# Causal linear attention, then a sign-weight gated feed-forward layer

A Trainium2 kernel in raw Bass for eight cores, and a series of changes to it. Each change is traced through the code, then its result is given.

The kernel projects 4 token tiles for each of 4 groups through a six-slot `wbuf` ring, runs a chunked causal linear-attention scan, applies the output projection and a layer norm, and quantises the rows into `xq`. The feed-forward part takes the signs of its weights, stages them in DRAM through the gpsimd engine, and multiplies in seven block products per step `n`, with a second layer norm at the end. Each engine runs its own program in order, and counting semaphores order everything between engines: `t_` for tensor, `v_` for vector, `a_` for scalar, `g_` for gpsimd and `s_` for DMA. While the tensor engine projects, the scalar engine signs weight strips between its evacuations and the gpsimd engine combines pairs of strips in `unit`. The `xq` rows of blocks 8 to 15 leave through the `xqs` buffers into `sxq` and are reloaded for the second feed-forward pass.

## The inputs

The reference program's inputs, by name, type and shape, before any split over the cores:

~~~text
L0_attn_hidden_states: float32 [8, 2048, 2048]
L0_attn_Wq: float32 [2048, 2048]
L0_attn_Wk: float32 [2048, 2048]
L0_attn_Wv: float32 [2048, 2048]
L0_attn_Wb: float32 [2048, 2048]
L0_attn_Wo: float32 [2048, 2048]
L0_ffn_W_g: float32 [8192, 2048]
L0_ffn_W_u: float32 [8192, 2048]
L0_ffn_W_d: float32 [2048, 8192]
~~~

## The kernel

This version passes the check below. Parts that the changes do not touch are left out, as marked.

~~~python
import contextlib
import numpy as np
import concourse.bass as bass
import concourse.mybir as mybir
from concourse.bass_utils import run_bass_kernel_spmd
F32 = mybir.dt.float32
BF16 = mybir.dt.bfloat16
F16 = mybir.dt.float16
FP8 = mybir.dt.float8e4
AF = mybir.ActivationFunctionType
ALU = mybir.AluOpType
AX = mybir.AxisListType
S = 2048
D = 2048
FH = 8192
NG = 4
NT = 4
NM = NG * NT
NB = S // 128
NDC = D // 128
NE = 8
NSTRIP = 192
NUNIT = NSTRIP // 2
NSA = 76
NRING = 3
LN_EPS = 1e-5
RMS_EPS = 1e-8
MAGIC = 12582912.0
# ... lines 29 to 34 left out
W_SLOT_OF_ACC = (4, 5, 0, 1)
def build():
    nc = bass.Bass("TRN2", target_bir_lowering=False, dynamic_dma_scratch_size=4096)
    def dram(name, shape, dt, kind="Internal"):
        return nc.dram_tensor(name, shape, dt, kind=kind).ap()
# ... lines 40 to 48 left out
    sh = dram("sh", [S, D], F32)
    sxq = dram("sxq", [4, 128, 4 * 1024], F16)
    sis = dram("sis", [S], F32)
    w8g = dram("w8g", [64, 128, 7 * 512], BF16)
    w8d = dram("w8d", [32, 128, 4 * 512], BF16)
    stack = contextlib.ExitStack()
    with stack:
        def at(name, cols, dt, offset):
            return nc.alloc_sbuf_tensor_at(name, [128, cols], dt, offset=offset)
        def sem(name):
            return stack.enter_context(nc.semaphore(name))
# ... lines 60 to 78 left out
        xqt = [at(f"xqt_{i}", 2048, BF16, F0 + 24576 + i * 4096) for i in range(2)]
        xqs = [at(f"xqs_{i}", 2048, F16, C0 + 28672 + i * 4096) for i in range(2)] + [
            at(f"xqs_{i}", 2048, F16, B0 + i * 4096) for i in range(2, 4)]
        xq = [[at(f"xq_{k}{n}", 4096, F16, A0 + (2 + k) * 16384 + n * 8192) for n in range(2)]
# ... lines 83 to 90 left out
        wd_w = [at(f"wd_{i}", 4096, FP8, B0 + 16384 + i * 4096) for i in range(4)]
        p1_sb = at("p1", 512, F32, C0 + 8192)
        u2_sb = at("u2", 512, F32, C0 + 10240)
        u3_sb = at("u3", 512, F32, C0 + 12288)
# ... lines 95 to 97 left out
        quad_out = ((0, 0), (1, 1), (1, 0), (0, 1))
        pb = [stack.enter_context(nc.psum_tensor(f"pb{i}", [128, 512], F32)) for i in range(4)]
        ps_att, ps_o, ps_st = pb[0], pb[1], pb[2]
        pr = [stack.enter_context(nc.psum_tensor(f"pr{i}", [128, 512], F32)) for i in range(4)]
        banks = pb + pr
        s_const = sem("const_in")
        s_x = [sem(f"x_in{i}") for i in range(2)]
        s_xr = [sem(f"x_back{i}") for i in range(2)]
        s_xsp = [sem(f"x_spilled{i}") for i in range(2)]
        s_w = [sem(f"w_in{i}") for i in range(6)]
        s_w0 = [sem(f"w_first{i}") for i in range(4)]
        s_ost = sem("o_out")
        s_ot = [sem(f"o_in{i}") for i in range(2)]
        s_xin = [sem(f"xrow_in{i}") for i in range(2)]
        s_h = [sem(f"h_out{i}") for i in range(2)]
        s_xqs = [sem(f"xq_out{i}") for i in range(4)]
        s_xqr = [sem(f"xq_in{i}") for i in range(2)]
        s_is = sem("is_out")
        s_isb = sem("is_in")
        s_si = [sem(f"strip_in{i}") for i in range(2)]
        s_so = [sem(f"strip_out{i}") for i in range(2)]
        s_gu = [sem(f"gu_in{i}") for i in range(NRING)]
        s_wd = [sem(f"wd_in{i}") for i in range(4)]
        s_acc = [sem(f"acc_in{i}") for i in range(8)]
        s_y = [sem(f"y_out{i}") for i in range(8)]
        t_proj = sem("proj_mm")
        t_kt = sem("k_transposed")
        t_att = sem("att_mm")
        t_o = sem("o_mm")
        t_st = sem("state_mm")
        t_wo = sem("wo_mm")
        t_tr = sem("xq_transposed")
        t_gu = sem("gu_product")
        t_d = sem("down_mm")
        v_set = sem("consts_set")
# ... lines 133 to 144 left out
        v_t = sem("xq_sums")
        v_u2 = sem("u2_done")
        v_u3 = sem("u3_done")
        v_c22 = sem("c22_taken")
# ... lines 149 to 161 left out
        a_xq = sem("xq_tok")
        a_p1 = sem("p1_copied")
        a_silu = sem("silu_done")
        a_sd3 = sem("ln2_sd")
        a_y = sem("y_done")
        g_s = [sem(f"signs_summed{i}") for i in range(4)]
        def n_proj(m, w, j):
            return (m * 4 + w) * 4 + j + 1
        def n_state(s):
            return s - s // 16 + 1
        def n_consumed(i):
            return n_proj((i // 4) * NT + NT - 1, i % 4, 3)
        def n_w(i):
            return 64 * (i // 6 + (1 if i % 6 else 0))
        def ffn_bank(is_u, k):
            return banks[(0 if is_u else 4) + k]
        def down_bank(tb, dg):
            return banks[(0 if tb % 2 else 4) + dg]
        def i_xqs(b):
            return b % 2 + (2 if b >= 12 else 0)
        def strips_due(m, i):
            return min(NSA, ((m - 1) * 12 + i + 1) * NSA // 166)
        def wo_slot(dg):
            return (16 + dg) % 6
        def gpsimd_program(e):
            def load_x(m):
                if m >= 2:
                    e.wait_ge(t_proj, 16 * (m - 1))
                    e.wait_ge(s_xsp[m % 2], 16)
                for c in range(4):
                    cs = slice(c * 2048, (c + 1) * 2048)
                    e.dma_start(xt[m % 2][:, cs], xt_h[m][:, cs]).then_inc(s_x[m % 2], 16)
            def load_w(i):
                if i >= 6:
                    e.wait_ge(t_proj, n_consumed(i - 6))
                for c in range(4):
                    cs = slice(c * 2048, (c + 1) * 2048)
                    e.dma_start(wbuf[i % 6][:, cs], wa_h[i][:, cs],
                                ).then_inc(s_w[i % 6] if i else s_w0[c], 16)
            def unit(n):
                s = s8[n % 2]
                ei, r = n // 12, n % 12
                e.wait_ge(a_sg, 2 * n + 2)
                if r >= 8:
                    e.dma_start(w8d[ei * 4 + r - 8], s[:, 0:4096].bitcast(BF16),
                                ).then_inc(s_so[n % 2], 16)
                    return
                a11, a21, a12, a22, s1, s2, s4 = (s[:, i * 1024:(i + 1) * 1024] for i in range(7))
                done = ei * 8 + r + 1
                e.tensor_tensor(s1, a21, a22, op=ALU.add, saturate=False).then_inc(g_s[0], 1)
                e.wait_ge(g_s[0], done)
                e.tensor_tensor(s2, s1, a11, op=ALU.subtract, saturate=False).then_inc(g_s[1], 1)
                e.tensor_tensor(a21, a11, a21, op=ALU.subtract, saturate=False).then_inc(g_s[2], 1)
                e.wait_ge(g_s[1], done)
                e.tensor_tensor(s4, a12, s2, op=ALU.subtract, saturate=False).then_inc(g_s[3], 1)
                e.wait_ge(g_s[2], done)
                e.wait_ge(g_s[3], done)
                e.dma_start(w8g[ei * 8 + r], s[:, :].bitcast(BF16)).then_inc(s_so[n % 2], 16)
            load_x(0)
            for i in range(4):
                load_w(i)
                if i == 0:
                    e.dma_start(mask[:, :], mask_h[:, :]).then_inc(s_const, 16)
                    e.dma_start(ident[:, :], ident_h[:, :]).then_inc(s_const, 16)
            load_x(1)
            load_x(2)
            units = 0
            for m in range(1, NM):
                for w in range(4):
                    while units < strips_due(m, min(w * 4 + 3, 11)) // 2:
                        unit(units)
                        units += 1
                    if m % 4 == 3 and w and m + w + 2 < 20:
                        load_w(m + w + 2)
                    elif m % 4 == 0 and w == 0:
                        load_w(m + 5)
                if m == 1:
                    load_x(3)
                    load_w(4)
                    load_w(5)
            for n in range(units, NUNIT):
                unit(n)
        def sync_program(e):
            def store_o(m):
                g, t = m // NT, m % NT
                e.wait_ge(v_o, 4 * (m + 1))
                e.dma_start(so[t][:, g * 2048:(g + 1) * 2048], ost[:, :]).then_inc(s_ost, 16)
            def load_o(t):
                if t < 2:
                    e.wait_ge(t_proj, 16 * (NM - 1 + t))
                else:
                    e.wait_ge(t_wo, 16 * (t - 1))
                e.wait_ge(s_ost, 16 * (13 + t))
                e.dma_start(ot[t % 2][:, :], so[t]).then_inc(s_ot[t % 2], 16)
            def load_xin(b):
                if b >= 2:
                    e.wait_ge(s_h[b % 2], 16 * (b // 2))
                    e.wait_ge(a_z, b - 1)
                else:
                    e.wait_ge(a_sg, NSA)
                e.dma_start(xin[b % 2][:, :], x_h[b * 128:(b + 1) * 128, :]).then_inc(s_xin[b % 2], 16)
            def store_h(b):
                e.wait_ge(a_h, b + 1)
                e.dma_start(sh[b * 128:(b + 1) * 128, :], xin[b % 2][:, :]).then_inc(s_h[b % 2], 16)
            def store_xq(b):
                e.wait_ge(v_tr, 2 * (b + 1))
                cs = slice((b % 4) * 1024, (b % 4 + 1) * 1024)
                for k in range(2):
                    e.dma_start(sxq[k * 2 + b // 4 - 2][:, cs], xqs[i_xqs(b)][:, k * 1024:(k + 1) * 1024],
                                ).then_inc(s_xqs[i_xqs(b)], 16)
            def share_is(ps):
                e.wait_ge(v_is, 8 * (ps + 1))
                with nc.allow_non_contiguous_dma(reason="1024 scales"):
                    e.dma_start(sis[ps * 1024:(ps + 1) * 1024].rearrange("(b p) -> p b", p=128),
                                iscol[:, ps * 8:(ps + 1) * 8]).then_inc(s_is, 16)
                e.wait_ge(s_is, 16 * (ps + 1))
                if ps:
                    e.wait_ge(v_g, 128)
                e.dma_start(isbc[:, :], sis[ps * 1024:(ps + 1) * 1024].partition_broadcast(128),
                            ).then_inc(s_isb, 16)
            def load_gu(n):
                if n >= NRING:
                    e.wait_ge(t_gu, 7 * (n - NRING + 1))
                elif n == NRING - 1:
                    for i in range(2):
                        e.wait_ge(s_xqs[i], 64)
                else:
                    e.wait_ge(t_o, 4 * NM)
                    e.wait_ge(s_ost, 16 * NM)
                u = n // 8 * 12 + n % 8
                if n < 64:
                    e.wait_ge(s_so[u % 2], 16 * (u // 2 + 1))
                e.dma_start(gu_w[n % NRING][:, :].bitcast(BF16), w8g[n % 64]).then_inc(s_gu[n % NRING], 16)
            def load_wd(qq):
                for dg in range(4):
                    if qq:
                        e.wait_ge(t_d, 32 * qq)
                    else:
                        e.wait_ge(t_wo, 4 * NB)
                    if qq < NE:
                        u = qq * 12 + 8 + dg
                        e.wait_ge(s_so[u % 2], 16 * (u // 2 + 1))
                    e.dma_start(wd_w[dg][:, :].bitcast(BF16), w8d[qq % NE * 4 + dg]).then_inc(s_wd[dg], 16)
            def store_y(ps, tb):
                e.wait_ge(a_y, ps * 8 + tb + 1)
                row = (ps * 8 + tb) * 128
                e.dma_start(y_h[row:row + 128, :], acc[tb][:, :]).then_inc(s_y[tb], 16)
            def load_acc(ps, tb):
                b = ps * 8 + tb
                if ps == 0:
                    e.wait_ge(t_wo, 4 * NB)
                    e.wait_ge(s_h[b % 2], 16 * (b // 2 + 1))
                else:
                    e.wait_ge(s_y[tb], 16)
                e.dma_start(acc[tb][:, :], sh[b * 128:(b + 1) * 128, :]).then_inc(s_acc[tb], 16)
# ... lines 317 to 333 left out
            for b in range(NB):
                if b == 2:
                    store_o(NM - 1)
                if b in (4, 8):
                    load_o(b // 4 + 1)
                store_h(b)
                if b + 2 < NB:
                    load_xin(b + 2)
                if b == 9:
                    share_is(0)
                if b >= 11:
                    store_xq(b - 3)
                if b == 10:
                    load_gu(0)
                    load_gu(1)
                if b == 15:
                    load_gu(2)
            for b in (13, 14, 15):
                store_xq(b)
            for ps in range(2):
                for q in range(NE):
                    qq = ps * NE + q
                    for i in range(8):
                        n = qq * 8 + i + NRING
                        if n < 128:
                            load_gu(n)
                        if i == 2:
                            load_wd(qq)
                        if qq == 0:
                            load_acc(0, i)
                        if qq == NE and i >= 2:
                            store_y(0, i - 2)
                        if qq == NE and i >= 3:
                            load_acc(1, i - 3)
                    if qq == NE:
                        store_y(0, 6)
                        load_acc(1, 5)
                        store_y(0, 7)
                        load_acc(1, 6)
                        load_acc(1, 7)
                    if qq == NE - 1:
                        e.wait_ge(t_gu, 7 * 64)
                        for i in range(4):
                            e.wait_ge(s_xqs[i], 64)
                        for k in range(2):
                            for i in range(2):
                                e.dma_start(xq[i][k][:, :], sxq[i * 2 + k]).then_inc(s_xqr[i], 16)
                        share_is(1)
            for tb in range(8):
                store_y(1, tb)
            for tb in range(8):
                e.wait_ge(s_y[tb], 32)
        def scalar_program(e):
            def load_strip(i):
                if i < NSTRIP:
                    e.dma_start(strip_f[i % 2][:, :], wf_h[i]).then_inc(s_si[i % 2], 16)
            def sign_strip(i):
                n, half = i // 2, i % 2
                s = s8[n % 2]
                e.wait_ge(s_si[half], 16 * (n + 1))
                if n >= 2:
                    e.wait_ge(s_so[n % 2], 16 * (n // 2))
                if i == NSA + 2:
                    e.wait_ge(t_tr, 2 * NB)
                if n % 12 < 8:
                    out = s[:, 0:4096].rearrange("p (a c) -> p a c", a=2)[
                        :, :, half * 1024:(half + 1) * 1024]
                    src = strip_f[half][:, :].rearrange("p (a c) -> p a c", a=2)
                else:
                    out = s[:, half * 2048:(half + 1) * 2048]
                    src = strip_f[half][:, :]
                e.activation(out, src, AF.Sign, saturate=False).then_inc(a_sg, 1)
                if i + 2 < NSTRIP and i + 2 != NSA and i + 2 != NSA + 1:
                    e.wait_ge(a_sg, i + 1)
                    load_strip(i + 2)
            def copy_p1(n):
                e.wait_ge(t_gu, 7 * n + 1)
                if n:
                    e.wait_ge(v_u2, n)
                e.activation(p1_sb[:, :], ffn_bank(n % 2, 0)[:, :], AF.Identity).then_inc(a_p1, 1)
            strips = 0
            for m in range(NM):
                par = m % 2
                for w in range(3):
                    for j in range(4):
                        bank = pr[j]
                        cs = slice(j * 512, (j + 1) * 512)
                        e.wait_ge(t_proj, n_proj(m, w, j))
                        if w == 0:
                            e.activation(q_sb[par][:, cs], bank[:, :], AF.Identity).then_inc(a_q, 1)
                        elif w == 1:
                            e.activation(k_sb[par][:, cs], bank[:, :], AF.Identity).then_inc(a_k, 1)
                        else:
                            e.activation(u_sb[par][:, cs], bank[:, :], AF.Sigmoid).then_inc(a_b, 1)
                        if m:
                            while strips < strips_due(m, w * 4 + j):
# ... lines 430 to 433 left out
                    load_strip(1)
            for b in range(NB):
                par = b % 2
                c = 40 * par
                e.wait_ge(v_set, 1)
                e.wait_ge(v_var, b + 1)
                e.activation(stats[:, c + 26:c + 27], stats[:, c + 25:c + 26], AF.Sqrt,
                             bias=stats[:, 88:89]).then_inc(a_sd, 1)
                e.wait_ge(v_nmr, b + 1)
                e.activation(xin[par][:, :], xin[par][:, :], AF.Identity,
                             bias=stats[:, c + 28:c + 29], scale=stats[:, c + 27:c + 28],
                             ).then_inc(a_h, 1)
                e.wait_ge(v_vr2, b + 1)
                e.activation(stats[:, c + 30:c + 31], stats[:, c + 29:c + 30], AF.Sqrt,
                             bias=stats[:, 89:90]).then_inc(a_sd2, 1)
                if b == NB - 1:
                    copy_p1(0)
                e.wait_ge(v_sc, b + 1)
                if b:
                    e.wait_ge(a_xq, b)
                else:
                    for i in range(2):
                        e.wait_ge(s_so[i], 16 * (NSA // 4))
                e.activation(zb[:, :], xin[par][:, :], AF.Identity,
                             bias=stats[:, 90:91], scale=stats[:, c + 33:c + 34],
                             ).then_inc(a_z, 1)
                e.wait_ge(a_z, b + 1)
                if b >= 2:
                    e.wait_ge(t_tr, 2 * (b - 1))
                e.activation(xqt[par][:, :], zb[:, :], AF.Identity,
                             bias=stats[:, 91:92]).then_inc(a_xq, 1)
            def ln2_sd(n):
                c = 40 * (n % 2)
                e.wait_ge(v_var2, n + 1)
                e.activation(stats[:, c + 26:c + 27], stats[:, c + 25:c + 26],
                             AF.Sqrt, bias=stats[:, 88:89]).then_inc(a_sd3, 1)
            def ln2_y(n):
                c = 40 * (n % 2)
                e.wait_ge(v_nmr2, n + 1)
                e.activation(acc[n % 8][:, :], acc[n % 8][:, :], AF.Identity,
                             bias=stats[:, c + 28:c + 29],
                             scale=stats[:, c + 27:c + 28]).then_inc(a_y, 1)
            for i in range(2):
                e.wait_ge(s_h[i], 16 * (NB // 2))
                load_strip(NSA + i)
            for qq in range(2 * NE):
                for i in range(8):
                    n, pair, is_u = qq * 8 + i, qq * 4 + i // 2, i % 2
                    if n:
                        copy_p1(n)
                    late = [t for t in range(8) if qq == NE and i and max(t - 1, 0) == i - 1]
                    for tb in late:
                        ln2_sd(tb)
                    if not is_u:
                        for k in range(4):
                            fb, th = quad_out[k]
                            fc = (i // 2) * 2 + fb
                            e.wait_ge(v_g, pair * 4 + k + 1)
                            if qq and i == 0 and k == 0:
                                e.wait_ge(t_d, 32 * qq)
                            if n in (4, 6) and k == 0:
                                e.wait_ge(s_xqs[n // 2], 64)
                            e.activation(p_sb[:, fc * 1024 + th * 512:fc * 1024 + (th + 1) * 512],
                                         ffn_bank(0, k)[:, :], AF.Silu).then_inc(a_silu, 1)
                            if qq and k == 0 and strips < NSTRIP:
                                sign_strip(strips)
                                strips += 1
                    else:
                        for k in range(2 if i == 7 else 1):
                            if qq and strips < NSTRIP:
                                sign_strip(strips)
                                strips += 1
                    for tb in late:
                        ln2_y(tb)
                for tb in range(8):
                    if strips < NSTRIP:
                        e.wait_ge(t_d, qq * 32 + tb * 4 + 1)
# ... lines 511 to 515 left out
        def tensor_program(e):
            def proj(m, w, j):
                g, par = m // NT, m % 2
                blk = g * 4 + w
                if j == 0:
                    if blk:
                        e.wait_ge(s_w[blk % 6], n_w(blk))
                    if w == 0 and m < NT:
                        e.wait_ge(s_x[par], 64 * (m // 2 + 1))
                    elif w == 0:
                        e.wait_ge(s_xr[par], 16 * (m // 2 - 1))
                if m == 0 and w == 0:
                    e.wait_ge(s_w0[j], 16)
                if w:
                    e.wait_ge((a_q, a_k, a_b)[w - 1], m * 4 + j + 1)
                elif m:
                    e.wait_ge(v_u, (m - 1) * 4 + j + 1)
                for dc in range(NDC):
                    if w < 2:
                        mm = e.matmul(pr[j][:, :],
                                      wbuf[blk % 6][:, j * 2048 + dc * 128:j * 2048 + (dc + 1) * 128],
                                      xt[par][:, dc * 512:(dc + 1) * 512],
                                      start=(dc == 0), stop=(dc == NDC - 1), skip_group_check=True)
                    else:
                        mm = e.matmul(pr[j][:, :],
                                      xt[par][:, dc * 512 + j * 128:dc * 512 + (j + 1) * 128],
# ... lines 542 to 544 left out
            def scan_a(m, c):
# ... lines 546 to 548 left out
                if s == 0:
                    e.wait_ge(s_const, 32)
                else:
                    e.wait_ge(v_kt, s)
                    e.wait_ge(v_mask, s)
                kt = pb[3][:, :].bitcast(BF16)
                for h in range(4):
                    cs = slice(h * 512 + c * 128, h * 512 + (c + 1) * 128)
                    mm = e.transpose(kt[:, h * 128:(h + 1) * 128], k_sb[par][:, cs], ident[:, :])
                mm.then_inc(t_kt, 1)
                for h in range(4):
                    cs = slice(h * 512 + c * 128, h * 512 + (c + 1) * 128)
                    mm = e.matmul(ps_att[:, h * 128:(h + 1) * 128], k_sb[par][:, cs],
                                  q_sb[par][:, cs], start=True, stop=True, skip_group_check=True)
                mm.then_inc(t_att, 1)
            def scan_b(m, c):
# ... lines 565 to 607 left out
            def transpose_xq(b):
                e.wait_ge(a_xq, b + 1)
                for half in range(2):
                    bank = pb[(b % 2) * 2 + half]
                    if b >= 2:
                        e.wait_ge(v_tr, 2 * (b - 2) + half + 1)
                    for d in range(8):
                        dc = half * 8 + d
                        mm = e.transpose(bank[:, :].bitcast(BF16)[:, d * 128:(d + 1) * 128],
                                         xqt[b % 2][:, dc * 128:(dc + 1) * 128], ident[:, :])
                    mm.then_inc(t_tr, 1)
# ... lines 619 to 641 left out
            def quad(qq, i):
# ... lines 643 to 647 left out
                for j, (a, x, k) in enumerate(products):
                    if j in (0, 1, 2, 4):
                        if n == 0:
                            e.wait_ge(v_wo, 4 * (NB - 1) + k + 1)
                        elif n == 1:
                            e.wait_ge(v_tr, 2 * NB - 2 if k < 2 else 2 * NB + k - 3)
                        elif i < 2:
                            e.wait_ge(v_acc, (qq - 1) * 32 + (6 + is_u) * 4 + k + 1)
                        else:
                            e.wait_ge(v_p if is_u else a_silu, 4 * (pair - 1) + k + 1)
                    elif j == 3:
                        e.wait_ge(a_p1, n + 1)
                    elif j == 5:
                        e.wait_ge(v_u3, n + 1)
                    else:
                        e.wait_ge(v_c22, n + 1)
                    for d in range(8):
                        mm = e.matmul(ffn_bank(is_u, k)[:, :].rearrange("p (b s) -> p b s", b=4),
# ... lines 666 to 669 left out
                                      skip_group_check=True)
                    mm.then_inc(t_gu, 1)
                    if n == 0 and j == 3:
                        transpose_xq(NB - 2)
# ... lines 674 to 700 left out
        def vector_program(e):
            def scan_a(m, c):
                s = m * 4 + c
                e.wait_ge(t_kt, s + 1)
                if s:
                    e.wait_ge(t_st, n_state(s - 1) if s % 16 else n_state(s - 2))
                e.tensor_copy(ktok[:, :], pb[3][:, :].bitcast(BF16)[:, 0:512]).then_inc(v_kt, 1)
                e.wait_ge(t_att, s + 1)
                if s == 0:
                    e.wait_ge(s_const, 32)
                else:
                    e.wait_ge(t_o, s)
                e.tensor_tensor(att[:, :], ps_att[:, :], mask[:, :], op=ALU.mult).then_inc(v_mask, 1)
            def scan_b(m, c):
                s = m * 4 + c
                e.wait_ge(t_o, s + 1)
                if c == 0 and m:
                    e.wait_ge(s_ost, 16 * m)
                e.tensor_copy(ost[:, :].rearrange("p (h s) -> p h s", h=4)[:, :, c * 128:(c + 1) * 128],
                              ps_o[:, :].rearrange("p (h s) -> p h s", h=4)).then_inc(v_o, 1)
                if s % 16 < 15:
                    e.wait_ge(t_st, n_state(s))
                    e.tensor_copy(st_sb[:, :], ps_st[:, :]).then_inc(v_st, 1)
            def mean_var(src, c, var_sem):
                e.drain()
                for i in range(4):
                    e.bn_stats(stats[:, c + i * 6:c + (i + 1) * 6], src[:, i * 512:(i + 1) * 512])
                e.drain()
                e.bn_aggr(stats[:, c + 24:c + 26], stats[:, c:c + 24]).then_inc(var_sem, 1)
            def scale_shift(c, nmr_sem):
                e.reciprocal(stats[:, c + 27:c + 28], stats[:, c + 26:c + 27])
                e.drain()
                e.tensor_scalar(stats[:, c + 28:c + 29], stats[:, c + 24:c + 25],
                                stats[:, c + 27:c + 28], -1.0,
                                op0=ALU.mult, op1=ALU.mult).then_inc(nmr_sem, 1)
            def ln1_add(b, dg):
                cs = slice(dg * 512, (dg + 1) * 512)
                x = xin[b % 2]
                e.wait_ge(t_wo, b * 4 + dg + 1)
                if dg == 0:
                    e.wait_ge(s_xin[b % 2], 16 * (b // 2 + 1))
                e.tensor_tensor(x[:, cs], x[:, cs], pr[dg][:, :], op=ALU.add).then_inc(v_wo, 1)
            def ln1_stats(b):
                c = 40 * (b % 2)
                mean_var(xin[b % 2], c, v_var)
                e.wait_ge(a_sd, b + 1)
                scale_shift(c, v_nmr)
                e.tensor_scalar(stats[:, c + 29:c + 30], stats[:, c + 25:c + 26],
                                stats[:, c + 27:c + 28], stats[:, c + 27:c + 28],
                                op0=ALU.mult, op1=ALU.mult).then_inc(v_vr2, 1)
# ... lines 751 to 758 left out
                e.tensor_scalar_mul(stats[:, c + 33:c + 34], stats[:, c + 32:c + 33],
                                    127.0).then_inc(v_sc, 1)
                e.wait_ge(a_sd2, b + 1)
                e.reciprocal(stats[:, c + 34:c + 35], stats[:, c + 30:c + 31])
                e.drain()
                e.tensor_scalar(iscol[:, b:b + 1], stats[:, c + 31:c + 32],
                                stats[:, c + 34:c + 35], 1.0 / 127.0,
                                op0=ALU.mult, op1=ALU.mult).then_inc(v_is, 1)
            def evac_xq(b):
                for half in range(2):
                    bank = pb[(b % 2) * 2 + half]
                    src = bank[:, :].bitcast(BF16)
                    if b < 8:
                        dst = xq[half][b // 4][:, (b % 4) * 1024:(b % 4 + 1) * 1024]
                    else:
                        dst = xqs[i_xqs(b)][:, half * 1024:(half + 1) * 1024]
                    e.wait_ge(t_tr, 2 * b + half + 1)
                    if b in (10, 11, 14, 15):
                        e.wait_ge(s_xqs[i_xqs(b)], 32)
                    e.tensor_copy(dst, src).then_inc(v_tr, 1)
            def xq_sum(i):
                out, a, b = ((sum_t1, xq[0][1], xq[0][0]), (sum_t3, xq[1][1], xq[0][1]),
                             (sum_t2, xq[1][1], sum_t1), (sum_t4, xq[1][0], sum_t2))[i]
                e.drain()
                e.tensor_tensor(out[:, :], a[:, :], b[:, :], op=ALU.subtract).then_inc(v_t, 1)
            def quad_final(qq, i, k):
                pair, is_u = qq * 4 + i // 2, i % 2
                fb, th = quad_out[k]
                fc = (i // 2) * 2 + fb
                bank = ffn_bank(is_u, k)
                if is_u:
                    ts = slice(fc * 1024 + th * 512, fc * 1024 + (th + 1) * 512)
                    e.wait_ge(a_silu, pair * 4 + k + 1)
                    e.tensor_tensor(p_sb[:, ts], p_sb[:, ts], bank[:, :], op=ALU.mult).then_inc(v_p, 1)
                else:
                    if i == 0 and qq % NE == 0 and k == 0:
                        e.wait_ge(s_isb, 16 * (qq // NE + 1))
                    e.tensor_tensor(bank[:, :], bank[:, :], isbc[:, th * 512:(th + 1) * 512],
                                    op=ALU.mult).then_inc(v_g, 1)
            def ln2_stats(n):
                mean_var(acc[n % 8], 40 * (n % 2), v_var2)
            def ln2_scale(n):
                e.wait_ge(a_sd3, n + 1)
                scale_shift(40 * (n % 2), v_nmr2)
            def quad(qq, i):
                n, is_u = qq * 8 + i, i % 2
                b0, b1, b2, b3 = (ffn_bank(is_u, k) for k in range(4))
                e.wait_ge(t_gu, 7 * n + 2)
                e.wait_ge(a_p1, n + 1)
                e.tensor_tensor(u2_sb[:, :], b1[:, :], p1_sb[:, :], op=ALU.add).then_inc(v_u2, 1)
                if n == 1:
                    evac_xq(NB - 1)
                e.wait_ge(t_gu, 7 * n + 3)
                e.drain()
                e.tensor_tensor(u3_sb[:, :], b2[:, :], u2_sb[:, :], op=ALU.add).then_inc(v_u3, 1)
                if qq == NE and i:
                    for tb in range(8):
                        if max(tb - 1, 0) == i - 1:
                            ln2_scale(tb)
                e.wait_ge(t_gu, 7 * n + 4)
                quad_final(qq, i, 0)
                if n == 0:
                    evac_xq(NB - 2)
                e.wait_ge(t_gu, 7 * n + 5)
                e.drain()
                e.tensor_tensor(b1[:, :], b3[:, :], u3_sb[:, :], op=ALU.add).then_inc(v_c22, 1)
                e.drain()
                quad_final(qq, i, 1)
                e.wait_ge(t_gu, 7 * n + 6)
                e.tensor_tensor(b2[:, :], b2[:, :], u2_sb[:, :], op=ALU.add)
                e.drain()
                quad_final(qq, i, 2)
                e.wait_ge(t_gu, 7 * n + 7)
                e.tensor_tensor(b3[:, :], b3[:, :], u2_sb[:, :], op=ALU.add)
                e.drain()
# ... lines 834 to 838 left out
            for m in range(NM):
                par = m % 2
                for i in range(16):
                    if i >= 12:
                        j = i - 12
                        cs = slice(j * 512, (j + 1) * 512)
                        e.wait_ge(t_proj, n_proj(m, 3, j))
                        e.wait_ge(a_b, m * 4 + j + 1)
# ... lines 847 to 877 left out
            for qq in range(2 * NE):
# ... lines 879 to 885 left out
                for tb in range(8):
                    for dg in range(4):
# ... lines 888 to 891 left out
                        e.scalar_tensor_tensor(
                            acc[tb][:, cs], down_bank(tb, dg)[:, :],
                            iscol[:, ps * 8 + tb:ps * 8 + tb + 1],
                            acc[tb][:, cs], op0=ALU.mult, op1=ALU.add).then_inc(v_acc, 1)
                    if qq == NE - 1 and 2 <= tb < 6:
                        if tb in (2, 4):
# ... lines 898 to 906 left out
            def _(e):
                sync_program(e)
            @block.scalar
            def _(e):
                scalar_program(e)
            @block.tensor
            def _(e):
                tensor_program(e)
            @block.vector
            def _(e):
                vector_program(e)
            @block.gpsimd
            def _(e):
                gpsimd_program(e)
# ... lines 921 to 934 left out
def _ffn_weights(wg, wu, wd):
    out = np.empty((NE, 24, 128, 2048), np.float32)
    for i, w in enumerate((wg, wu)):
        blk = w.reshape(NE, 4, 2, 128, NDC, 128).transpose(0, 1, 2, 5, 4, 3)
        for j in range(2):
            out[:, 2 * i + j:16:4] = blk[:, :, j].reshape(NE, 4, 128, 2048)
    out[:, 16:] = wd.reshape(4, 512, NE, 2, 4, 128).transpose(2, 0, 3, 5, 4, 1).reshape(
        NE, 8, 128, 2048)
    return out.reshape(NSTRIP, 128, 2048)
def kernel(L0_attn_hidden_states, L0_attn_Wq, L0_attn_Wk, L0_attn_Wv,
           L0_attn_Wb, L0_attn_Wo, L0_ffn_W_g, L0_ffn_W_u, L0_ffn_W_d):
    def host(a):
        return np.asarray(a, dtype=np.float32)
    x = host(L0_attn_hidden_states)
    shared = {
# ... lines 950 to 952 left out
        "maskb": np.ascontiguousarray(np.tile(np.triu(np.ones((128, 128), np.float32)), (1, 4))),
# ... lines 954 to 963 left out
~~~

## The check

Each version is built for the chip and then run in the instruction-level simulator with its race detector on. The run must end, and the outputs must be finite and agree with the reference within bounds. A version can fail by a data race (a PSUM bank conflict among them), a semaphore race, a deadlock, NaN or inf, wrong values, a read of memory that it has not written, or a refusal by the build. The simulator fills memory that was never written with NaN and refuses most reads of bytes that still belong to an earlier tile.

## Change 1, to the kernel above

~~~diff
--- before.py
+++ after.py
@@ -373,8 +373,6 @@
                         load_acc(1, 7)
                     if qq == NE - 1:
                         e.wait_ge(t_gu, 7 * 64)
-                        for i in range(4):
-                            e.wait_ge(s_xqs[i], 64)
                         for k in range(2):
                             for i in range(2):
                                 e.dma_start(xq[i][k][:, :], sxq[i * 2 + k]).then_inc(s_xqr[i], 16)
~~~

The change removes the sync engine's four waits on `s_xqs` that stood before the reload of `xq` from `sxq`. Two things are to be checked: whether `load_gu(2)`'s wait on `s_xqs[0]` and `s_xqs[1]` covers every store made from `xqs[0]` and `xqs[1]`, and whether `t_gu` can reach `7 * 64` only after the scalar engine's waits on `s_xqs[2]` and `s_xqs[3]`.

`store_xq(b)` issues two stores and adds 2 × 16 to `s_xqs[i_xqs(b)]`. `i_xqs` gives 0 to blocks 8 and 10, 1 to 9 and 11, 2 to 12 and 14, 3 to 13 and 15, so each total is 64. `load_gu(2)` takes `elif n == NRING - 1:` and waits for 64 on `s_xqs[0]` and `s_xqs[1]`. Those are full totals, so the stores of blocks 8 to 11 have landed, and the wait stands earlier in the sync engine's own program than the reload.

At `k == 0` of `n` 4 and 6 the scalar engine waits for 64 on `s_xqs[n // 2]`, the full totals of 2 and 3. `copy_p1(63)`, which makes the 64th `a_p1`, comes later in that program. On the tensor engine product `j == 3` of `n` 63 waits for `a_p1` 64, and with seven increments per `n` the count 7 * 64 includes that product. The sync engine's `e.wait_ge(t_gu, 7 * 64)` therefore follows the stores of blocks 12 to 15, and all 16 stores precede the reload.

Verdict: it passes the check.

Result: the version passed the check.

## Change 2, on top of change 1

~~~diff
--- before.py
+++ after.py
@@ -110,7 +110,7 @@
         s_ot = [sem(f"o_in{i}") for i in range(2)]
         s_xin = [sem(f"xrow_in{i}") for i in range(2)]
         s_h = [sem(f"h_out{i}") for i in range(2)]
-        s_xqs = [sem(f"xq_out{i}") for i in range(4)]
+        s_xqs = [sem(f"xq_out{i}") for i in range(2)]
         s_xqr = [sem(f"xq_in{i}") for i in range(2)]
         s_is = sem("is_out")
         s_isb = sem("is_in")
@@ -177,8 +177,8 @@
             return banks[(0 if is_u else 4) + k]
         def down_bank(tb, dg):
             return banks[(0 if tb % 2 else 4) + dg]
-        def i_xqs(b):
-            return b % 2 + (2 if b >= 12 else 0)
+        def xqs_of(b):
+            return xqs[b % 2 + (2 if b >= 12 else 0)]
         def strips_due(m, i):
             return min(NSA, ((m - 1) * 12 + i + 1) * NSA // 166)
         def wo_slot(dg):
@@ -267,8 +267,8 @@
                 e.wait_ge(v_tr, 2 * (b + 1))
                 cs = slice((b % 4) * 1024, (b % 4 + 1) * 1024)
                 for k in range(2):
-                    e.dma_start(sxq[k * 2 + b // 4 - 2][:, cs], xqs[i_xqs(b)][:, k * 1024:(k + 1) * 1024],
-                                ).then_inc(s_xqs[i_xqs(b)], 16)
+                    e.dma_start(sxq[k * 2 + b // 4 - 2][:, cs], xqs_of(b)[:, k * 1024:(k + 1) * 1024],
+                                ).then_inc(s_xqs[b % 2], 16)
             def share_is(ps):
                 e.wait_ge(v_is, 8 * (ps + 1))
                 with nc.allow_non_contiguous_dma(reason="1024 scales"):
@@ -489,8 +489,9 @@
                             e.wait_ge(v_g, pair * 4 + k + 1)
                             if qq and i == 0 and k == 0:
                                 e.wait_ge(t_d, 32 * qq)
-                            if n in (4, 6) and k == 0:
-                                e.wait_ge(s_xqs[n // 2], 64)
+                            if n == 0 and k == 0:
+                                for j in range(2):
+                                    e.wait_ge(s_xqs[j], 128)
                             e.activation(p_sb[:, fc * 1024 + th * 512:fc * 1024 + (th + 1) * 512],
                                          ffn_bank(0, k)[:, :], AF.Silu).then_inc(a_silu, 1)
                             if qq and k == 0 and strips < NSTRIP:
@@ -769,10 +770,10 @@
                     if b < 8:
                         dst = xq[half][b // 4][:, (b % 4) * 1024:(b % 4 + 1) * 1024]
                     else:
-                        dst = xqs[i_xqs(b)][:, half * 1024:(half + 1) * 1024]
+                        dst = xqs_of(b)[:, half * 1024:(half + 1) * 1024]
                     e.wait_ge(t_tr, 2 * b + half + 1)
                     if b in (10, 11, 14, 15):
-                        e.wait_ge(s_xqs[i_xqs(b)], 32)
+                        e.wait_ge(s_xqs[b % 2], 32 * (b // 2 - 4))
                     e.tensor_copy(dst, src).then_inc(v_tr, 1)
             def xq_sum(i):
                 out, a, b = ((sum_t1, xq[0][1], xq[0][0]), (sum_t3, xq[1][1], xq[0][1]),
~~~

The change counts the `xqs` stores on two semaphores by block parity instead of four, and gathers the scalar engine's waits at the first Silu. Two things are to be checked: whether `load_gu(2)`'s wait for 64 proves that the stores of blocks 8 to 11 have landed, and whether both `s_xqs` can reach 128 without anything that follows that Silu, `evac_xq(NB - 1)` included.

`store_xq` now adds to `s_xqs[b % 2]`, so blocks 8, 10 and 12 add 32 each to `s_xqs[0]`. At `b == 15` the sync engine runs `store_xq(12)` and then `load_gu(2)`, which waits for 64. Block 8's 32 are in before block 10 is stored, because `evac_xq(10)` waits for `32 * (b // 2 - 4)`, which is 32. `evac_xq(12)` has no such wait, and `store_xq(12)` waits only for `v_tr` 26. The four stores of blocks 10 and 12 can be in flight together, and any 32 of their 64 increments bring the count to 64. The Trainium skill's DMA page says completion is not FIFO per issuing engine. The wait does not prove that block 10 has landed: a semaphore race.

`s_xqs[1]` reaches 128 only with `store_xq(15)`, which waits for `v_tr` 32. `evac_xq(NB - 1)` stands behind `a_p1` 2, and `copy_p1(1)` follows the waiting Silu. That deadlock is a second fault, met later because `store_xq(15)` follows `load_gu(2)` on the sync engine.

Verdict: it fails with a semaphore race.

Result: the version failed with a semaphore race.

~~~text
SemaphoreRace: SP (I-315) waits for semaphore $124 xq_out0 >= 64, which can be met by SP (I-303) (incremented it to 48), SP (I-304) (incremented it to 64) and also by SP (I-313) (incremented it to 80), SP (I-314) (incremented it to 96): on hardware the wait may pass after either.
~~~

## Change 3, to the kernel above

~~~diff
--- before.py
+++ after.py
@@ -491,8 +491,9 @@
                             e.wait_ge(v_g, pair * 4 + k + 1)
                             if qq and i == 0 and k == 0:
                                 e.wait_ge(t_d, 32 * qq)
-                            if n in (4, 6) and k == 0:
-                                e.wait_ge(s_xqs[n // 2], 64)
+                            if n == 0 and k == 0:
+                                for j in range(2):
+                                    e.wait_ge(s_xqs[j], 128)
                             e.activation(p_sb[:, fc * 1024 + th * 512:fc * 1024 + (th + 1) * 512],
                                          ffn_bank(0, k)[:, :], AF.Silu).then_inc(a_silu, 1)
                             if qq and k == 0 and strips < NSTRIP:
~~~

The change replaces the scalar engine's waits on `s_xqs[2]` and `s_xqs[3]` at `n` 4 and 6 with waits for 128 on `s_xqs[0]` and `s_xqs[1]` at `n` 0. Two things are to be checked: whether the Silu writes to `p_sb` stay ordered after the stores that read `xqs[2]` and `xqs[3]`, and whether `store_xq` brings `s_xqs[0]` and `s_xqs[1]` to 128 before that Silu.

Blocks 12 and 14 count on `s_xqs[2]`, blocks 13 and 15 on `s_xqs[3]`, 64 in total each. The removed lines waited for those totals; the new ones name semaphores that count only blocks 8 to 11, so they say nothing about the stores from `xqs[2]` and `xqs[3]`. The Silu writes at `n` 4 and 6 stand behind the Silu of `n` 0.

`store_xq` runs once for each block 8 to 15. Among these `i_xqs` is 0 only for 8 and 10, so `s_xqs[0]` receives 2 × 2 × 16 = 64 in the whole program. The wait for 128 before the first Silu of `n` 0 can never be met.

The scalar engine stops there with `a_p1` at 1 from `copy_p1(0)`. The vector engine waits for `a_p1` 2 in `quad` of `n` 1, ahead of `evac_xq(NB - 1)`, so `v_tr` stays at 30. The tensor engine's `k` 2 product of `n` 1 needs 31, and `store_xq(15)` on the sync engine needs 32. The gpsimd engine's `unit(38)` needs `a_sg` 78 while 76 strips are signed. All five engines stop.

Verdict: it deadlocks.

Result: the version deadlocked.

~~~text
DeadlockException: Deadlock detected!
simulate(): machine quiescent with 5 timeline(s) still parked — deadlock:
  Core 0: ACT is stuck at I-1867 (EventSemaphore, just before kernel.py:497): xq_out0 (Sem124) is 64 and must be >= 128. Everything found on this core that adds to it has run; SP I-304 (DMACopy, kernel.py:270) is the last in program order.
  Core 0: SP is stuck at I-325 (EventSemaphore, just before kernel.py:270): xq_evac (Sem180) is 30 and must be >= 32. DVE I-25458 (TensorCopy, kernel.py:779) would add 1, but comes 4 instructions after I-25454, where DVE is stuck; 1 more instruction would add to it.
[cut]
~~~

## Change 4, to the kernel above

~~~diff
--- before.py
+++ after.py
@@ -346,10 +346,9 @@
                 if b == 10:
                     load_gu(0)
                     load_gu(1)
-                if b == 15:
-                    load_gu(2)
             for b in (13, 14, 15):
                 store_xq(b)
+            load_gu(2)
             for ps in range(2):
                 for q in range(NE):
                     qq = ps * NE + q
@@ -359,8 +358,9 @@
                             load_gu(n)
                         if i == 2:
                             load_wd(qq)
-                        if qq == 0:
-                            load_acc(0, i)
+                            if qq == 0:
+                                for tb in range(8):
+                                    load_acc(0, tb)
                         if qq == NE and i >= 2:
                             store_y(0, i - 2)
                         if qq == NE and i >= 3:
~~~

The change moves `load_gu(2)` behind the last three `store_xq` calls and issues all eight `load_acc(0, tb)` together after `load_wd(0)`. Two things are to be checked: whether `v_tr` reaches the count `store_xq(15)` awaits using only the weights of `load_gu(0)` and `load_gu(1)`, and whether every `acc` buffer's bytes are free of earlier use once `t_gu` reaches 21.

`load_gu(n)` fills `gu_w[n % NRING]`, so the moved call fills slot 2, for step `n` 2. `store_xq(15)`, now ahead of it, waits for `v_tr` 32. The tensor engine's `n == 1` products wait for `v_tr` 30 when `k < 2`, 31 for `k` 2 and 32 for `k` 3, all before any product of `n` 2. `evac_xq(NB - 1)` needs `t_gu` 9 and `a_p1` 2; `copy_p1(1)` supplies the latter after `t_gu` 8 and the `n` 0 Silus, which wait on `v_g` up to 4. `v_tr` thus reaches 32 on slots 0 and 1.

`load_acc(0, tb)` carries its own waits, `t_wo` at `4 * NB` and `s_h`. `W_SLOT_OF_ACC = (4, 5, 0, 1)` names the same slots that `wo_slot(dg)` gives the output-projection weights, and `t_wo` 64 is the last product reading them. At `i == 2` the loads follow `load_gu(5)`, which waits for `t_gu` 7 * 3 = 21, and `load_wd(0)`, which itself waits for `t_wo` 64. The `s_h` counts asked for are at most 64 of the 128 that the scalar engine awaited before its FFN loop. Every buffer is free and every row of `sh` is stored.

Verdict: it passes the check.

Result: the version passed the check.

## Change 5, to the kernel above

~~~diff
--- before.py
+++ after.py
@@ -224,6 +224,8 @@
                     e.dma_start(mask[:, :], mask_h[:, :]).then_inc(s_const, 16)
                     e.dma_start(ident[:, :], ident_h[:, :]).then_inc(s_const, 16)
             load_x(1)
+            load_w(4)
+            load_w(5)
             load_x(2)
             units = 0
             for m in range(1, NM):
@@ -231,14 +233,10 @@
                     while units < strips_due(m, min(w * 4 + 3, 11)) // 2:
                         unit(units)
                         units += 1
-                    if m % 4 == 3 and w and m + w + 2 < 20:
-                        load_w(m + w + 2)
-                    elif m % 4 == 0 and w == 0:
-                        load_w(m + 5)
+                    if m % 4 == 3 and m + 3 + w < 20:
+                        load_w(m + 3 + w)
                 if m == 1:
                     load_x(3)
-                    load_w(4)
-                    load_w(5)
             for n in range(units, NUNIT):
                 unit(n)
         def sync_program(e):
~~~

The change issues `load_w(4)` and `load_w(5)` before `load_x(2)`, and places each later group of four `load_w` calls in the four `w` steps where `m % 4 == 3`. Two things are to be checked: whether `wbuf[4]` and `wbuf[5]` are free at the earlier point, and whether `t_proj` reaches each `n_consumed(i - 6)` with only the `unit` calls issued before that `load_w`.

`load_w(i)` fills `wbuf[i % 6]` and waits only `if i >= 6:`. Loads 0 to 3 take slots 0 to 3, so loads 4 and 5 are the first into theirs. `proj` reads slot 4 at `blk` 4, hence at `m` 4, after `s_w[4]` reaches `n_w(4)` = 64, four chunks of 16. The earlier issue overtakes no use of either slot.

At a step with `m % 4 == 3`, `load_w(m + 3 + w)` waits for `n_consumed(m - 3 + w)`, which equals `n_proj(m, w, 3)`: 52, 56, 60, 64 at `m` 3. `sign_strip(i)` needs the store of unit `i // 2 - 2`. At `m` 3, `w` 3, the last Sigmoid that `proj` awaits follows 35 * 76 // 166 = 16 strips; strip 15 needs unit 5, and units 0 to 7 are issued. At `w` 0 the strips awaited are those before the last Sigmoid of `m` 2: 10 strips, so unit 2, with six units issued. The same lead of two units holds at `m` 7, 11 and 15. The weights of `m` 4 to 15 were requested at earlier steps, so `t_proj` reaches each count.

Verdict: it passes the check.

Result: the version passed the check.

## Change 6, on top of change 5

~~~diff
--- before.py
+++ after.py
@@ -227,6 +227,7 @@
             load_w(4)
             load_w(5)
             load_x(2)
+            load_x(3)
             units = 0
             for m in range(1, NM):
                 for w in range(4):
@@ -235,8 +236,6 @@
                         units += 1
                     if m % 4 == 3 and m + 3 + w < 20:
                         load_w(m + 3 + w)
-                if m == 1:
-                    load_x(3)
             for n in range(units, NUNIT):
                 unit(n)
         def sync_program(e):
~~~

The change moves `load_x(3)` from the end of the `m == 1` pass to before the gpsimd loop over `m`. Two things are to be checked: whether `s_xsp[1]` reaches 16 without any later gpsimd work, and whether `t_proj` can reach 32 before any `unit` has run, given the `s_so` waits in the `sign_strip` calls that the scalar engine makes during `m == 1`.

`load_x(3)` first executes `e.wait_ge(t_proj, 16 * (m - 1))`, a wait for 32, and only then waits for `s_xsp[1]` at 16. The second wait stands behind the first on the gpsimd engine, so `t_proj` decides.

The count 32 is `n_proj(1, 3, 3)`. Before that projection the tensor engine waits for `a_b` 1 * 4 + 3 + 1 = 8, the Sigmoid of `m` 1 at `w` 2, `j` 3. Between its activations the scalar engine signs strips up to `strips_due(1, w * 4 + j)`: 9 * 76 // 166 = 4 at index 8, and 11 * 76 // 166 = 5 at index 10. After the Sigmoid at `j` 2, with `a_b` at 7, it therefore enters `sign_strip(4)`. There `n` is 2, and it waits for `s_so[0]` at 16, the store that ends `unit(0)`.

`unit(0)` is first called in the gpsimd loop over `m`, now behind `load_x(3)`. The gpsimd engine waits for the 32nd `t_proj`, the tensor engine for the eighth `a_b`, and the scalar engine for the first `s_so[0]`. The circle is closed.

Verdict: it deadlocks.

Result: the version deadlocked.

~~~text
DeadlockException: Deadlock detected!
simulate(): machine quiescent with 5 timeline(s) still parked — deadlock:
  Core 0: PE waits for ACT, ACT waits for PL, PL waits for PE.
  Core 0: PE is stuck at I-4102 (EventSemaphore, just before kernel.py:537): beta_done (Sem192) is 7 and must be >= 8. ACT I-965 (Activation, kernel.py:424) would add 1, but comes 5 instructions after I-960, where ACT is stuck; 56 more instructions would add to it.
  Core 0: ACT is stuck at I-960 (EventSemaphore, just before kernel.py:402): strip_out0 (Sem134) is 0 and must be >= 16. PL I-29667 (DMACopy, kernel.py:219) would add 16, but comes 15 instructions after I-29652, where PL is stuck; 47 more instructions would add to it.
[cut]
~~~
